# A change to a kernel

A Trainium2 kernel in raw Bass. Each change is traced through the code before it is run; then its result is given, and at the end why.

## The inputs

From the reference program:

~~~python
kernel_name = 'mk_dlrm_tower_d1_rec_r8_0800b3'
~~~

The reference program's inputs, by name, type and shape:

~~~text
r_dense_t: float32 [512, 256]
ids: int32 [512, 26]
tbl_0: float32 [1250, 64]
tbl_1: float32 [12500, 64]
tbl_2: float32 [12500, 64]
tbl_3: float32 [1250, 64]
tbl_4: float32 [1000, 64]
tbl_5: float32 [1000, 64]
tbl_6: float32 [12500, 64]
tbl_7: float32 [1250, 64]
tbl_8: float32 [1250, 64]
tbl_9: float32 [1250, 64]
tbl_10: float32 [1000, 64]
tbl_11: float32 [12500, 64]
tbl_12: float32 [1000, 64]
tbl_13: float32 [1000, 64]
tbl_14: float32 [1000, 64]
tbl_15: float32 [125000, 64]
tbl_16: float32 [1250, 64]
tbl_17: float32 [125000, 64]
tbl_18: float32 [1250, 64]
tbl_19: float32 [125000, 64]
tbl_20: float32 [12500, 64]
tbl_21: float32 [12500, 64]
tbl_22: float32 [1000, 64]
tbl_23: float32 [1000, 64]
tbl_24: float32 [12500, 64]
tbl_25: float32 [1000, 64]
W_top1: float32 [768, 512]
b_top1: float32 [512]
W_top2: float32 [512, 256]
b_top2: float32 [256]
W_top3: float32 [256, 1]
L0_rec_Wd: float32 [128, 256]
L0_rec_gd: float32 [128]
L0_rec_bd: float32 [128]
L0_rec_Ws: float32 [128, 64]
L0_rec_gs: float32 [128]
L0_rec_bs: float32 [128]
L0_rec_Wsi: float32 [32, 26]
L0_rec_gsi: float32 [32]
L0_rec_bsi: float32 [32]
L0_rec_Wl: float32 [512, 528]
L0_rec_gl: float32 [512]
L0_rec_bl: float32 [512]
~~~

## The kernel

This version passes the check below. Parts that the changes do not touch are left out, as marked.

~~~python
import numpy as np
import concourse.bass as bass
from concourse import mybir
from contextlib import ExitStack
BATCH = 512
N_SP = 26
D_SP = 64
E = 128
PROJ = 32
D_DENSE = 256
MAXD = 512
DIMS = 384
H1, H2 = 512, 256
EPS = 1e-5
P = 128
TILES = BATCH // P
HALF = P // 2
GROUPS = HALF * N_SP // P
CHUNKS = 4
EX = HALF // CHUNKS
SLOTS = 2 * EX // 4
COLS = EX * PROJ
LAST_OF = [((EX * (m + 1)) * N_SP - 1) // P for m in range(CHUNKS)]
PAIRS = [list(range(0 if m == 0 else LAST_OF[m - 1] + 1, LAST_OF[m] + 1)) for m in range(CHUNKS)]
NEEDS = [list(range(EX * m * N_SP // P, LAST_OF[m] + 1)) for m in range(CHUNKS)]
FIRST_EX = [P * g // N_SP for g in range(GROUPS)]
SPAN = max((P * g + P - 1) // N_SP - FIRST_EX[g] + 1 for g in range(GROUPS))
PAIR_CHUNKS = PROJ // 2 * PROJ // P
EXTRA = 2 + 2 * PROJ
GRAM = 2 + PROJ
DUP = PROJ // 2
ZB = 2 + (GRAM + DUP) * PROJ
def feature_pairs():
    k = 1 + np.arange(PAIR_CHUNKS)[:, None, None] * 4 + np.arange(4)[None, :, None]
    first = np.broadcast_to(np.arange(PROJ)[None, None, :], (PAIR_CHUNKS, 4, PROJ))
    return first.reshape(PAIR_CHUNKS, P), ((first + k) % PROJ).reshape(PAIR_CHUNKS, P), \
        np.broadcast_to(k, first.shape).reshape(PAIR_CHUNKS, P)
def example_order():
    order = np.zeros(P, np.int64)
    for b in range(P):
        half, m, i = b // HALF, b % HALF // EX, b % EX
        order[32 * (i % 4) + SLOTS * m + (EX // 4) * half + i // 4] = b
    return order
def dlrm_tower(nc, table, ids, setup_a, setup_b, w_pairs, w_dense_token, w_top1, w_top1_dense, w_top2, dense, w_dense, out):
    F32, BF16, I32 = mybir.dt.float32, mybir.dt.bfloat16, mybir.dt.int32
    ALU, ACT, AX = mybir.AluOpType, mybir.ActivationFunctionType, mybir.AxisListType
    HT = H1 // P
    ctx = ExitStack()
    with ctx:
        def sb(name, shape, dt=F32):
            return ctx.enter_context(nc.sbuf_tensor(name, shape, dt))
        def bank(name, cols=512):
            return ctx.enter_context(nc.psum_tensor(name, [P, cols], F32))
        def sem(name):
            return ctx.enter_context(nc.semaphore(name))
# ... lines 56 to 58 left out
        A = sb("setup_a_sb", [P, setup_a.shape[1]])
        B = sb("setup_b_sb", [P, setup_b.shape[1]])
        a_at, b_at = [0], [0]
        def part(of, at, n):
            at[0] += n
            return of[:, at[0] - n:at[0]]
# ... lines 65 to 77 left out
        gl = part(B, b_at, 3)
        bl = part(B, b_at, 3)
        b1 = part(B, b_at, HT)
# ... lines 81 to 86 left out
        ones = sb("ones", [P, P])
# ... lines 88 to 101 left out
        wx = sb("wx", [PROJ, MAXD])
        wf = sb("wf", [EXTRA, MAXD])
        m_sel = sb("m_sel", [P, PAIR_CHUNKS, EXTRA])
        m_tmp = sb("m_tmp", [P, PAIR_CHUNKS, EXTRA])
        m_x = sb("m_x", [PROJ, EXTRA])
        w1 = sb("w1", [P, 3, H1])
        w1_d = sb("w1_d", [P, 2, H1])
        w2 = sb("w2", [P, HT, H2])
        bias1 = sb("bias1", [P, HT])
        dn = sb("dn", [P, 2, BATCH])
        wd = sb("wd", [P, 2, E])
        xt = sb("xt", [P, BATCH])
        x_sq = sb("x_sq", [P, BATCH])
        x_std = sb("x_std", [P, BATCH])
        x_sum = sb("x_sum", [P, TILES])
        h1_dense = sb("h1_dense", [P, HT, BATCH])
        rows_t = sb("rows_t", [P, 4, P])
        prod = sb("prod", [P, 4, 2, D_SP])
        q_var = sb("q_var", [P, 4, 2])
# ... lines 121 to 145 left out
        p_g = bank("p_g")
        p_a = bank("p_a")
        p_b = bank("p_b")
        def sems(*names):
            return [ctx.enter_context(nc.semaphore(name)) for name in names]
        ids_in, a_in, b_in, wp_in, w1_in, w1_d_in, w2_in, dn_in = sems(
            "ids_in", "a_in", "b_in", "wp_in", "w1_in", "w1_d_in", "w2_in", "dn_in")
        ones_made, tok_ones_made, dve_step, idx_made = sems("ones_made", "tok_ones_made", "dve_step", "idx_made")
        ws_centred, col_sums, ws_ws, x_proj, x_var, x_squared, x_rooted, extra_done, sums_done, bias_done = sems(
            "ws_centred", "col_sums", "ws_ws", "x_proj", "x_var", "x_squared", "x_rooted", "extra_done", "sums_done",
            "bias_done")
        wsi_ready, wsc_ready, quad_ready, wd_ready, proj_ready, shift_ready, select_ready, x_ready = sems(
            "wsi_ready", "wsc_ready", "quad_ready", "wd_ready", "proj_ready", "shift_ready", "select_ready", "x_ready")
        dense_done, dense_out, pair_means, extra_mean, pairs_ready, wf_ready, bias_ready, top_ready = sems(
            "dense_done", "dense_out", "pair_means", "extra_mean", "pairs_ready", "wf_ready", "bias_ready", "top_ready")
        sums_out, = sems("sums_out")
        gathered = sems(*[f"gathered{m}" for m in range(CHUNKS)])
        rt_done, rt_out, q_done, prod_done, q_red, q_rooted, q_inverted, rows_scaled, mix_done, mix_out = sems(
            "rt_done", "rt_out", "q_done", "prod_done", "q_red", "q_rooted", "q_inverted", "rows_scaled",
            "mix_done", "mix_out")
        y_done, y_squared, y_red, y_rooted, y_inverted, tok_made, x_put, gram_done, gram_out = sems(
            "y_done", "y_squared", "y_red", "y_rooted", "y_inverted", "tok_made", "x_put", "gram_done", "gram_out")
        z_turned, zb_made, zt_done, zt_out, zc_done, zc_out, z_squared, z_summed, zvar_done, z_rooted = sems(
            "z_turned", "zb_made", "zt_done", "zt_out", "zc_done", "zc_out", "z_squared", "z_summed", "zvar_done",
            "z_rooted")
        z_inverted, h1_done, h1_scaled, h1_summed, h1_out, h2_done, h2_out, out_done, out_put, stored = sems(
            "z_inverted", "h1_done", "h1_scaled", "h1_summed", "h1_out", "h2_done", "h2_out", "out_done", "out_put",
            "stored")
        block = ctx.enter_context(nc.Block())
        def back(t, m, k):
            return (t, m - k) if k <= m else (t - 1, m - k + CHUNKS)
        def real(t, m=0):
            return not isinstance(t, int) or 0 <= t < TILES
        def n(t, m=0):
            return CHUNKS * t + m + 1
        def free_after(eng, sem, count):
            if not isinstance(count, int) or count > 0:
                eng.wait_ge(sem, count)
        def chunk_cols(g, m):
            lo = max(FIRST_EX[g], EX * m)
            hi = min((P * g + P - 1) // N_SP, EX * m + EX - 1) + 1
            return (lo - EX * m) * PROJ, (hi - EX * m) * PROJ, lo - FIRST_EX[g], hi - FIRST_EX[g]
        @block.sync
        def _(sp):
            sp.dma_start(ids_sb[:, :, :], ids).then_inc(ids_in, 16)
            sp.dma_start(A[:, :], setup_a).then_inc(a_in, 16)
            sp.dma_start(wd[:, :, :], w_dense).then_inc(dn_in, 16)
            sp.dma_start(dn[:, :, :], dense).then_inc(dn_in, 16)
            sp.dma_start(w1_d[:, :, :], w_top1_dense).then_inc(w1_d_in, 16)
            sp.dma_start(B[:, :], setup_b).then_inc(b_in, 16)
            sp.dma_start(wp[:, :, :], w_pairs).then_inc(wp_in, 16)
            sp.dma_start(wx[:, :], w_dense_token).then_inc(wp_in, 16)
            sp.wait_ge(gathered[0], 32 * len(PAIRS[0]))
            for k in range(3):
                sp.dma_start(w1[:, k, :], w_top1[:, k, :]).then_inc(w1_in, 16)
            for k in range(HT // 2):
                sp.dma_start(w2[:, 2 * k:2 * k + 2, :], w_top2[:, 2 * k:2 * k + 2, :]).then_inc(w2_in, 16)
            sp.wait_ge(out_put, TILES)
            sp.dma_start(out, y_sb[:, :]).then_inc(stored, 16)
            sp.wait_ge(stored, 16)
        @block.gpsimd
        def _(pool):
            pool.wait_ge(ids_in, 16)
            pool.tensor_tensor(idx[:, :, :], ids_sb[:, 0:TILES, :],
                               ids_sb[:, TILES:TILES + 1, :].broadcast_to([P, TILES, 2 * GROUPS]), ALU.add)\
                .then_inc(idx_made, 1)
            pool.wait_ge(idx_made, 1)
            for t in range(TILES):
                for m in range(CHUNKS):
                    if t:
                        pool.wait_ge(mix_done, n(t - 1, min(m + 1, CHUNKS - 1)))
                    for g in PAIRS[m]:
                        for half in range(2):
                            c = half * GROUPS + g
                            pool.indirect_dma_start(
                                out=rows[:, g, half, :], out_offset=None, in_=table,
                                in_offset=bass.IndirectOffsetOnAxis(ap=idx[:, t, c:c + 1], axis=0))\
                                .then_inc(gathered[m], 16)
        @block.tensor
        def _(pe):
            pe.wait_ge(ones_made, 1)
            pe.wait_ge(a_in, 16)
            pe.matmul(p_rt[:, 0:P], centre, ws2, start=True, stop=True)
            pe.matmul(p_rt[:, P:2 * P], ws2, centre, start=True, stop=True).then_inc(ws_centred, 1)
            pe.wait_ge(wsi_ready, 1)
            pe.matmul(p_q[0:9, 0:PROJ], ones[0:N_SP, 0:9], wsi_c[:, :], start=True, stop=True).then_inc(col_sums, 1)
            pe.wait_ge(wsc_ready, 1)
            pe.matmul(p_mix[:, 0:P], wsc[:, :], wsc[:, :], start=True, stop=True).then_inc(ws_ws, 1)
            pe.wait_ge(wd_ready, 1)
            pe.wait_ge(dn_in, 32)
            for k in range(2):
                mm = pe.matmul(p_a[:, :], wd[:, k, :], dn[:, k, :], start=(k == 0), stop=(k == 1))
            mm.then_inc(x_proj, 1)
            pe.wait_ge(x_squared, 1)
            pe.matmul(p_b[:, :], ones[:, :], x_sq[:, :], start=True, stop=True).then_inc(x_var, 1)
            def dense_share(h):
                at = {0: p_y[:, 0:BATCH], 1: p_y[:, BATCH:2 * BATCH], 2: p_g[:, :], 3: p_b[:, :]}[h]
                pe.wait_ge(w1_d_in, 16)
                if h == 3:
                    pe.wait_ge(x_rooted, 1)
                for k in range(2):
                    mm = pe.matmul(at, w1_d[:, k, h * P:(h + 1) * P], dn[:, k, :], start=(k == 0), stop=(k == 1))
                mm.then_inc(dense_done, 1)
            def extra_weights(chunks):
                pe.wait_ge(select_ready, 1)
                pe.wait_ge(dense_out, HT)
                for c in chunks:
                    pe.matmul(p_b[0:EXTRA, :], m_sel[:, c, :], wp[:, c, :], start=(c == 0), stop=False)
                if PAIR_CHUNKS - 1 in chunks:
                    pe.matmul(p_b[0:EXTRA, :], m_x[:, :], wx[:, :], start=False, stop=True).then_inc(extra_done, 1)
            def token_sums():
                pe.wait_ge(x_ready, TILES)
                for t in range(TILES):
                    mm = pe.matmul(p_a[:, t:t + 1], xt[:, t * P:(t + 1) * P], ones[:, 0:1], start=True, stop=True)
                mm.then_inc(sums_done, 1)
            def top_bias():
                pe.wait_ge(wf_ready, 1)
                pe.wait_ge(w1_in, 48)
                for h in range(HT):
                    for k in range(3):
                        mm = pe.matmul(p_b[:, h:h + 1], w1[:, k, h * P:(h + 1) * P], bl[:, k:k + 1],
                                       start=(k == 0), stop=(k == 2))
                mm.then_inc(bias_done, 1)
            def transpose_rows(t, m):
                pe.wait_ge(gathered[m], 32 * len(PAIRS[m]) * (t + 1))
                for i, g in enumerate(PAIRS[m]):
                    mm = pe.transpose(p_rt[:, i * P:(i + 1) * P],
                                      rows[:, g, :, :].rearrange("p h d -> p (h d)"), ident)
                mm.then_inc(rt_done, 1)
            def quad_rows(t, m):
                pe.wait_ge(rt_out, n(t, m))
                for i in range(len(PAIRS[m])):
                    mm = pe.matmul(p_q[:, i * P:(i + 1) * P], rows_t[:, i, :], quad[:, :], start=True, stop=True)
                mm.then_inc(q_done, 1)
            def mix_tables(t, m):
                pe.wait_ge(rows_scaled, n(t, m))
                for i, g in enumerate(NEEDS[m]):
                    lo, hi, j0, j1 = chunk_cols(g, m)
                    mm = pe.matmul(p_mix[:, lo:hi], rows[:, g, :, :].rearrange("p h d -> p (h d)"),
                                   proj[:, g, j0:j1, :], start=(i == 0), stop=(i == len(NEEDS[m]) - 1),
                                   skip_group_check=True)
                mm.then_inc(mix_done, 1)
            def widen(t, m):
                pe.wait_ge(mix_out, n(t, m))
                for half in range(2):
                    free_after(pe, tok_made, 2 * n(t, m) - 3 + half)
                    o = p_y[:, half * COLS:(half + 1) * COLS]
                    r = slice(half * D_SP, (half + 1) * D_SP)
                    pe.matmul(o, ws_g[r, :], mix[r, :], start=True, stop=False)
                    pe.matmul(o, shift_l[:, :], shift_r[:, :, :], start=False, stop=True).then_inc(y_done, 1)
            def token_products(t, m):
                pe.wait_ge(tok_made, 2 * n(t, m))
                pe.wait_ge(x_put, n(t, m))
                free_after(pe, gram_out, n(t, m) - 1)
                for b in range(2 * EX):
                    j, s = b % 4, (EX // 4) * (b // EX) + b % EX // 4
                    mm = pe.matmul(p_g[32 * j:32 * j + 32, s * GRAM:(s + 1) * GRAM], tok[:, m % 2, b, 2:GRAM],
                                   tok[:, m % 2, b, :], start=True, stop=True)
                mm.then_inc(gram_done, 1)
            def turn_features(t):
                pe.wait_ge(zb_made, t + 1)
                free_after(pe, out_put, t)
                pe.transpose(p_b[0:EXTRA, 0:P], zb[:, 0:EXTRA], ident)
                for c in range(PAIR_CHUNKS):
                    mm = pe.transpose(p_a[:, c * P:(c + 1) * P], zp[:, c * P:(c + 1) * P], ident)
                mm.then_inc(zt_done, 1)
            def interact(t):
                pe.wait_ge(zt_out, t + 1)
                for o in range(4):
                    for c in range(PAIR_CHUNKS):
                        pe.matmul(p_a[:, o * P:(o + 1) * P], wp[:, c, o * P:(o + 1) * P], zt[:, c, :],
                                  start=(c == 0), stop=False)
                    mm = pe.matmul(p_a[:, o * P:(o + 1) * P], wf[:, o * P:(o + 1) * P],
                                   zt[0:EXTRA, PAIR_CHUNKS, :], start=False, stop=True)
                mm.then_inc(zc_done, 1)
            def feature_variance(t):
                pe.wait_ge(z_summed, t + 1)
                pe.matmul(p_b[:, 0:P], ones[:, :], z_sum[:, :], start=True, stop=True).then_inc(zvar_done, 1)
            def top1(t):
                pe.wait_ge(zc_out, t + 1)
                for h in range(HT):
                    for k in range(3):
                        mm = pe.matmul(p_a[:, h * P:(h + 1) * P], w1[:, k, h * P:(h + 1) * P], zc[:, k, :],
                                       start=(k == 0), stop=(k == 2))
                mm.then_inc(h1_done, 1)
            def top2(t):
                pe.wait_ge(h1_out, t + 1)
                for o in range(H2 // P):
                    for k in range(HT):
                        mm = pe.matmul(p_b[:, o * P:(o + 1) * P], w2[:, k, o * P:(o + 1) * P], h1[:, k, :],
                                       start=(k == 0), stop=(k == HT - 1))
                mm.then_inc(h2_done, 1)
            def top3(t):
                pe.wait_ge(h2_out, t + 1)
                for k in range(H2 // P):
                    mm = pe.matmul(p_a[0:1, 0:P], w3[:, k:k + 1], h2[:, k, :], start=(k == 0), stop=(k == 1))
                mm.then_inc(out_done, 1)
            def step(t, m):
                before, third = back(t, m, 1), back(t, m, 3)
                if real(t):
                    transpose_rows(t, m)
                if m == 0 and isinstance(t, int) and t == 0:
                    dense_share(1)
                if m == 1 and real(t - 2):
                    feature_variance(t - 2)
                if real(*before):
                    mix_tables(*before)
                if m == 0 and real(t - 2):
                    interact(t - 2)
                if m == 2 and real(t - 2):
                    top2(t - 2)
                if real(t):
                    quad_rows(t, m)
                if m == 3 and real(t - 1):
                    turn_features(t - 1)
                if real(*third):
                    token_products(*third)
                if m == 1 and real(t - 2):
                    top1(t - 2)
                if m == 2 and real(t - 2):
                    top3(t - 2)
                if real(*before):
                    widen(*before)
            dense_share(0)
            pe.wait_ge(quad_ready, 1)
            pe.wait_ge(proj_ready, 1)
            step(0, 0)
            dense_share(2)
            dense_share(3)
            pe.wait_ge(dense_out, 2)
            pe.wait_ge(shift_ready, 1)
            step(0, 1)
            pe.wait_ge(proj_ready, 2)
            step(0, 2)
            extra_weights([0, 1])
            step(0, 3)
            extra_weights([2, 3])
            step(1, 0)
            token_sums()
            step(1, 1)
            top_bias()
            step(1, 2)
            pe.wait_ge(sums_out, 1)
            pe.wait_ge(bias_ready, 1)
            step(1, 3)
            pe.wait_ge(pairs_ready, PAIR_CHUNKS)
            pe.wait_ge(top_ready, 1)
            pe.wait_ge(w2_in, 32)
            with pe.Fori(2, TILES) as t:
                for m in range(CHUNKS):
                    step(t, m)
            for t in range(TILES, TILES + 2):
                for m in range(3 if t > TILES else CHUNKS):
                    step(t, m)
        @block.scalar
        def _(act):
            act.wait_ge(a_in, 16)
            act.activation(q_std[:, 0, 0:1], eps, ACT.Sqrt)
            act.wait_ge(x_proj, 1)
            act.activation(x_sq[:, :], p_a[:, :], ACT.Square, scale=float(E) ** -0.5).then_inc(x_squared, 1)
            act.wait_ge(x_var, 1)
            act.activation(x_std[:, :], p_b[:, :], ACT.Sqrt, bias=eps).then_inc(x_rooted, 1)
            def rows_out(t, m):
                act.wait_ge(rt_done, n(t, m))
                w = len(PAIRS[m]) * P
                act.activation(rows_t[:, 0:len(PAIRS[m]), :], p_rt[:, 0:w], ACT.Copy).then_inc(rt_out, 1)
            def mix_move(t, m):
                act.wait_ge(mix_done, n(t, m))
                act.activation(mix[:, :], p_mix[:, :], ACT.Copy).then_inc(mix_out, 1)
            def row_root(t, m):
                act.wait_ge(q_red, n(t, m))
                k = len(PAIRS[m])
                act.activation(q_std[:, 0:k, :], q_var[:, 0:k, :], ACT.Sqrt, bias=eps).then_inc(q_rooted, 1)
            def gram_move(t, m):
                if m == 0:
                    free_after(act, zb_made, t)
                act.wait_ge(gram_done, n(t, m))
                act.activation(grams[:, :, m * SLOTS:(m + 1) * SLOTS].rearrange("p c s -> p s c"),
                               p_g[:, 0:SLOTS * GRAM].rearrange("p (s c) -> p s c", c=GRAM),
                               ACT.Copy).then_inc(gram_out, 1)
            def put_dense_token(t, m):
                if isinstance(t, int):
                    act.wait_ge(x_ready, t + 1)
                src = xt[:, bass.ds(t * P, P)].rearrange("p (j s) -> p s j", j=4)[:, m * SLOTS:(m + 1) * SLOTS, :]
                act.activation(tok[:, m % 2, :, 0].rearrange("p (s j) -> p s j", j=4), src, ACT.Copy)\
                    .then_inc(x_put, 1)
            def square(t, m):
                for half in range(2):
                    act.wait_ge(y_done, 2 * n(t, m) - 1 + half)
                    act.activation(sq[:, half * COLS:(half + 1) * COLS], p_y[:, half * COLS:(half + 1) * COLS],
                                   ACT.Square, scale=float(PROJ) ** -0.5).then_inc(y_squared, 1)
            def token_root(t, m):
                act.wait_ge(y_red, 2 * n(t, m))
                act.activation(y_std[:, :], y_var[:, :], ACT.Sqrt, bias=eps).then_inc(y_rooted, 1)
            def dense_move(h):
                act.wait_ge(dense_done, h + 1)
                at = {0: p_y[:, 0:BATCH], 1: p_y[:, BATCH:2 * BATCH], 2: p_g[:, :], 3: p_b[:, :]}[h]
                act.activation(h1_dense[:, h, :], at, ACT.Copy).then_inc(dense_out, 1)
            def centre_extra():
                act.wait_ge(extra_mean, 1)
                act.activation(wf[:, :], p_b[0:EXTRA, :], ACT.Identity, bias=less_mean_x).then_inc(wf_ready, 1)
            def scale_pairs(c):
                act.wait_ge(pair_means, 1)
                act.wait_ge(extra_done, 1)
                act.activation(wp[:, c, :], wp[:, c, :], ACT.Identity, bias=less_mean[:, c:c + 1],
                               scale=aa[:, c:c + 1]).then_inc(pairs_ready, 1)
            def finish_top():
                act.wait_ge(bias_ready, 1)
                for h in range(HT):
                    act.activation(h1_dense[:, h, :], h1_dense[:, h, :], ACT.Identity, bias=bias1[:, h:h + 1])
                for k in range(3):
                    i = act.activation(w1[:, k, :], w1[:, k, :], ACT.Copy, scale=gl[:, k:k + 1])
                i.then_inc(top_ready, 1)
            def features_out(t):
                act.wait_ge(zt_done, t + 1)
                act.activation(zt[:, 0:PAIR_CHUNKS, :], p_a[:, :], ACT.Copy)
                act.activation(zt[0:EXTRA, PAIR_CHUNKS, :], p_b[0:EXTRA, 0:P], ACT.Copy).then_inc(zt_out, 1)
            def interactions_out(t):
                act.wait_ge(zc_done, t + 1)
                act.activation(zc[:, :, :], p_a[:, :], ACT.Copy).then_inc(zc_out, 1)
                act.wait_ge(zc_out, t + 1)
                act.activation(z_sq[:, :, :], zc[:, :, :], ACT.Square, scale=float(MAXD) ** -0.5).then_inc(z_squared, 1)
            def feature_root(t):
                act.wait_ge(zvar_done, t + 1)
                act.activation(z_std[:, :], p_b[:, 0:P], ACT.Sqrt, bias=eps).then_inc(z_rooted, 1)
            def relu1(t):
                act.wait_ge(h1_summed, t + 1)
                act.activation(h1[:, :, :], h1_pre[:, :, :], ACT.Relu).then_inc(h1_out, 1)
            def relu2(t):
                act.wait_ge(h2_done, t + 1)
                for o in range(H2 // P):
                    i = act.activation(h2[:, o, :], p_b[:, o * P:(o + 1) * P], ACT.Relu, bias=b2[:, o:o + 1])
                i.then_inc(h2_out, 1)
            def outputs(t):
                act.wait_ge(out_done, t + 1)
                act.activation(y_sb[:, bass.ds(t * P, P)], p_a[0:1, 0:P], ACT.Copy).then_inc(out_put, 1)
            def step(t, m):
                before, second, third = (back(t, m, k) for k in (1, 2, 3))
                if real(t):
                    rows_out(t, m)
                if m == 1 and real(t - 2):
                    feature_root(t - 2)
                if real(*second):
                    token_root(*second)
                if real(*before):
                    mix_move(*before)
                if m == 0 and real(t - 2):
                    interactions_out(t - 2)
                if m == 2 and real(t - 2):
                    relu2(t - 2)
                if m == 3 and real(t - 1):
                    features_out(t - 1)
                if real(t):
                    row_root(t, m)
                if real(*third):
                    gram_move(*third)
                if m == 2 and real(t - 2):
                    outputs(t - 2)
                if real(*before):
                    put_dense_token(*before)
                    square(*before)
                if m == 1 and real(t - 2):
                    relu1(t - 2)
            dense_move(0)
            step(0, 0)
            for h in range(1, HT):
                dense_move(h)
            for m in range(1, CHUNKS):
                step(0, m)
            step(1, 0)
            centre_extra()
            scale_pairs(0)
            scale_pairs(1)
            step(1, 1)
            scale_pairs(2)
            scale_pairs(3)
            step(1, 2)
            step(1, 3)
            finish_top()
            with act.Fori(2, TILES) as t:
                for m in range(CHUNKS):
                    step(t, m)
            for t in range(TILES, TILES + 2):
                for m in range(3 if t > TILES else CHUNKS):
                    step(t, m)
        @block.vector
        def _(dve):
            steps = [0]
            def done(i):
                steps[0] += 1
                i.then_inc(dve_step, 1)
                dve.wait_ge(dve_step, steps[0])
            dve.memset(ones[:, :], 1.0).then_inc(ones_made, 1)
            dve.memset(tok[:, :, :, 1], 1.0)
            done(dve.memset(zb[:, 1:2], 1.0))
# ... lines 541 to 543 left out
            done(dve.tensor_scalar(mean_t, mean_t, 1.0 / PROJ, None, ALU.mult))
            dve.tensor_scalar(wsi_c[:, :], wsi_t, mean_t, None, ALU.subtract).then_inc(wsi_ready, 1)
            dve.wait_ge(ws_centred, 1)
            dve.tensor_copy(wsc[:, :], p_rt[:, 0:P]).then_inc(wsc_ready, 1)
# ... lines 548 to 558 left out
            def make_proj(g0, g1):
                wide = [P, g1 - g0, SPAN, PROJ]
                dve.tensor_tensor(proj[:, g0:g1, :, :], wsi_rows[:, g0:g1, :].unsqueeze(2).broadcast_to(wide),
                                  own[:, g0:g1, :].unsqueeze(3).broadcast_to(wide), ALU.mult).then_inc(proj_ready, 1)
# ... lines 563 to 580 left out
            dve.tensor_copy(shift_r[:, :, :], split[:, 0, E:E + PROJ].unsqueeze(1).broadcast_to([9, EX, PROJ]))\
                .then_inc(shift_ready, 1)
            def dense_token(t):
                at = slice(t * P, (t + 1) * P)
                dve.wait_ge(x_rooted, 1)
                done(dve.reciprocal(xt[:, at], x_std[:, at]))
                done(dve.tensor_tensor(xt[:, at], xt[:, at], p_a[:, at], ALU.mult))
                dve.tensor_scalar(xt[:, at], xt[:, at], gd, bd, ALU.mult, ALU.add).then_inc(x_ready, 1)
            def selectors():
                dve.wait_ge(b_in, 16)
                dve.tensor_tensor(ac, gb[:, 0, :], gb[:, 3, :], ALU.mult)
                dve.tensor_tensor(ca, gb[:, 1, :], gb[:, 2, :], ALU.mult)
                dve.tensor_tensor(cc, gb[:, 2, :], gb[:, 3, :], ALU.mult)
                done(dve.tensor_tensor(aa, gb[:, 0, :], gb[:, 1, :], ALU.mult))
                wide = [P, PAIR_CHUNKS, EXTRA]
                done(dve.tensor_tensor(m_sel[:, :, :], hot[:, 0, :, :], ac.unsqueeze(2).broadcast_to(wide), ALU.mult))
                for w, s in ((1, ca), (2, cc)):
                    done(dve.tensor_tensor(m_tmp[:, :, :], hot[:, w, :, :], s.unsqueeze(2).broadcast_to(wide), ALU.mult))
                    done(dve.tensor_tensor(m_sel[:, :, :], m_sel[:, :, :], m_tmp[:, :, :], ALU.add))
                done(dve.tensor_scalar(m_x[:, :], hot_x[:, 0, :], gb_x[:, 0:1], None, ALU.mult))
                dve.wait_ge(wp_in, 32)
                dve.scalar_tensor_tensor(out=m_x[:, :], in0=hot_x[:, 1, :], scalar=gb_x[:, 1:2], in1=m_x[:, :],
                                         op0=ALU.mult, op1=ALU.add).then_inc(select_ready, 1)
            def pair_sums(chunks):
                for c in chunks:
                    i = dve.tensor_reduce(row_sum[:, c:c + 1], wp[:, c, :], AX.X, ALU.add)
                if PAIR_CHUNKS - 1 in chunks:
                    done(i)
                    dve.scalar_tensor_tensor(out=less_mean, in0=row_sum, scalar=-1.0 / MAXD, in1=aa, op0=ALU.mult,
                                             op1=ALU.mult).then_inc(pair_means, 1)
            def extra_sums():
                dve.wait_ge(extra_done, 1)
                done(dve.tensor_reduce(row_sum_x, p_b[0:EXTRA, :], AX.X, ALU.add))
                dve.tensor_scalar(less_mean_x, row_sum_x, -1.0 / MAXD, None, ALU.mult).then_inc(extra_mean, 1)
            def scale_rows(t, m):
                k, g0 = len(PAIRS[m]), PAIRS[m][0]
                here = rows[:, g0:g0 + k, :, :]
                dve.wait_ge(q_done, n(t, m))
                dve.tensor_tensor(prod[:, 0:k, :, :], p_q[:, 0:k * P].rearrange("p (g h d) -> p g h d", h=2, d=D_SP),
                                  here, ALU.mult).then_inc(prod_done, 1)
                dve.wait_ge(prod_done, n(t, m))
                dve.tensor_reduce(q_var[:, 0:k, :], prod[:, 0:k, :, :], AX.X, ALU.add).then_inc(q_red, 1)
                dve.wait_ge(q_rooted, n(t, m))
                dve.reciprocal(q_inv[:, 0:k, :], q_std[:, 0:k, :]).then_inc(q_inverted, 1)
                dve.wait_ge(q_inverted, n(t, m))
                dve.tensor_tensor(here, here, q_inv[:, 0:k, :].unsqueeze(3).broadcast_to([P, k, 2, D_SP]),
                                  ALU.mult).then_inc(rows_scaled, 1)
            def token_variance(t, m):
                for half in range(2):
                    dve.wait_ge(y_squared, 2 * n(t, m) - 1 + half)
                    dve.tensor_reduce(y_var[:, half * EX:(half + 1) * EX],
                                      sq[:, half * COLS:(half + 1) * COLS].rearrange("p (b q) -> p b q", q=PROJ),
                                      AX.X, ALU.add).then_inc(y_red, 1)
            def make_tokens(t, m):
                dve.wait_ge(y_rooted, n(t, m))
                dve.reciprocal(y_inv[:, :], y_std[:, :]).then_inc(y_inverted, 1)
                dve.wait_ge(y_inverted, n(t, m))
                free_after(dve, gram_done, n(t, m) - 2)
                for half in range(2):
                    b = slice(half * EX, (half + 1) * EX)
                    dve.tensor_tensor(tok[:, m % 2, b, 2:GRAM],
                                      p_y[:, half * COLS:(half + 1) * COLS].rearrange("p (b q) -> p b q", q=PROJ),
                                      y_inv[:, b].unsqueeze(2).broadcast_to([P, EX, PROJ]), ALU.mult)\
                        .then_inc(tok_made, 1)
            def features(t):
                dve.wait_ge(gram_out, n(t, CHUNKS - 1))
                free_after(dve, zt_done, t)
                dve.transpose(zb[:, 2:2 + GRAM * PROJ], grams[:, :, :].rearrange("p c s -> p (c s)"))\
                    .then_inc(z_turned, 1)
                dve.wait_ge(z_turned, 2 * t + 1)
                dve.tensor_copy(zb[:, 0:1], x_sum[:, bass.ds(t, 1)])
                at = 2 + GRAM * PROJ
                dve.tensor_copy(zb[:, at:at + DUP * PROJ], zb[:, 2 + 2 * PROJ:2 + (2 + DUP) * PROJ])\
                    .then_inc(z_turned, 1)
                dve.wait_ge(z_turned, 2 * t + 2)
                base = zb[:, EXTRA + PROJ:EXTRA + PROJ + 1]
                diagonals = bass.AP(base.tensor, base.offset, [base.ap[0], [PROJ, PROJ // 2], [PROJ + 1, PROJ]])
                dve.tensor_copy(zp[:, :].rearrange("p (k q) -> p k q", q=PROJ), diagonals).then_inc(zb_made, 1)
            def sum_squares(t):
                dve.wait_ge(z_squared, t + 1)
                dve.tensor_reduce(z_sum[:, :], z_sq[:, :, :].rearrange("p o b -> p b o"), AX.X, ALU.add)\
                    .then_inc(z_summed, 1)
            def invert_deviation(t):
                dve.wait_ge(z_rooted, t + 1)
                dve.reciprocal(z_inv[:, :], z_std[:, :]).then_inc(z_inverted, 1)
            def first_layer(t):
                dve.wait_ge(z_inverted, t + 1)
                dve.wait_ge(h1_done, t + 1)
                free_after(dve, h1_out, t)
                dve.tensor_tensor(h1_pre[:, :, :], p_a[:, :].rearrange("p (h b) -> p h b", h=HT),
                                  z_inv[:, :].unsqueeze(1).broadcast_to([P, HT, P]), ALU.mult).then_inc(h1_scaled, 1)
                dve.wait_ge(h1_scaled, t + 1)
                dve.tensor_tensor(h1_pre[:, :, :], h1_pre[:, :, :], h1_dense[:, :, bass.ds(t * P, P)], ALU.add)\
                    .then_inc(h1_summed, 1)
            def step(t, m):
                before, second = (back(t, m, k) for k in (1, 2))
                if real(*second):
                    make_tokens(*second)
                if m == 1 and real(t - 2):
                    invert_deviation(t - 2)
                if real(t):
                    scale_rows(t, m)
                if m == 0 and real(t - 2):
                    sum_squares(t - 2)
                if m == 1 and real(t - 2):
                    first_layer(t - 2)
                if m == 2 and real(t - 1):
                    features(t - 1)
                if real(*before):
                    token_variance(*before)
            dve.wait_ge(b_in, 16)
            dense_token(0)
            step(0, 0)
            make_proj(LAST_OF[0] + 1, GROUPS)
            step(0, 1)
            selectors()
            step(0, 2)
            dense_token(1)
            pair_sums([0, 1])
            step(0, 3)
            dense_token(2)
            dense_token(3)
            pair_sums([2, 3])
            step(1, 0)
            extra_sums()
            step(1, 1)
            dve.wait_ge(sums_done, 1)
            dve.tensor_copy(x_sum[:, :], p_a[:, 0:TILES]).then_inc(sums_out, 1)
            step(1, 2)
            dve.wait_ge(bias_done, 1)
            dve.tensor_tensor(bias1[:, :], p_b[:, 0:HT], b1, ALU.add).then_inc(bias_ready, 1)
            step(1, 3)
            dve.wait_ge(top_ready, 1)
            with dve.Fori(2, TILES) as t:
                for m in range(CHUNKS):
                    step(t, m)
            for t in range(TILES, TILES + 2):
                for m in range(2 if t > TILES else CHUNKS):
                    step(t, m)
def kernel(**inputs):
    import concourse.bacc as bacc
    from concourse.bass_utils import run_bass_kernel_spmd
# ... lines 723 to 726 left out
    def cols(*parts):
        out = []
        for p in parts:
            p = np.asarray(p, np.float32).reshape(p.shape[0], -1)
            out.append(np.concatenate([p, np.zeros((P - p.shape[0], p.shape[1]), np.float32)]))
        return np.ascontiguousarray(np.concatenate(out, axis=1))
    def halves(v, k):
        return v.reshape(k, P).T
    flat = np.arange(GROUPS * P).reshape(GROUPS, P)
    of_table, of_example = flat % N_SP, flat // N_SP
    offsets = np.tile(starts[of_table].T, (1, 2))
# ... lines 738 to 772 left out
    w1 = x["W_top1"]
    w1, w1_dense = (w.reshape(-1, P, H1).transpose(1, 0, 2) for w in (w1[:DIMS], w1[MAXD:]))
# ... lines 775 to 782 left out
    args = [nc.dram_tensor(k, v.shape, mybir.dt.from_np(v.dtype), kind="ExternalInput").ap()
            for k, v in arrays.items()]
    out = nc.dram_tensor("out_y", (1, BATCH), mybir.dt.float32, kind="ExternalOutput").ap()
# ... lines 786 to 792 left out
~~~

## The check

Each version is built for the chip and then run in the instruction-level simulator with its race detector on. The run must end, and the outputs must be finite and agree with the reference within bounds. A version can fail by a data race, a semaphore race, a deadlock, NaN or inf, wrong values, a read of memory that it has not written, or a refusal by the build. The simulator fills memory that was never written with NaN and refuses most reads of bytes that still belong to an earlier tile.

## Change 1, to the kernel above

~~~diff
--- before.py
+++ after.py
@@ -13,6 +13,7 @@
 H1, H2 = 512, 256
 EPS = 1e-5
 P = 128
+WAKE = 10
 TILES = BATCH // P
 HALF = P // 2
 GROUPS = HALF * N_SP // P
@@ -108,6 +109,7 @@
         w1_d = sb("w1_d", [P, 2, H1])
         w2 = sb("w2", [P, HT, H2])
         bias1 = sb("bias1", [P, HT])
+        bias_row = sb("bias_row", [1, H1])
         dn = sb("dn", [P, 2, BATCH])
         wd = sb("wd", [P, 2, E])
         xt = sb("xt", [P, BATCH])
@@ -158,7 +160,8 @@
             "wsi_ready", "wsc_ready", "quad_ready", "wd_ready", "proj_ready", "shift_ready", "select_ready", "x_ready")
         dense_done, dense_out, pair_means, extra_mean, pairs_ready, wf_ready, bias_ready, top_ready = sems(
             "dense_done", "dense_out", "pair_means", "extra_mean", "pairs_ready", "wf_ready", "bias_ready", "top_ready")
-        sums_out, = sems("sums_out")
+        sums_out, bias_out, bias_turned = sems("sums_out", "bias_out", "bias_turned")
+        share_ready, = sems("share_ready")
         gathered = sems(*[f"gathered{m}" for m in range(CHUNKS)])
         rt_done, rt_out, q_done, prod_done, q_red, q_rooted, q_inverted, rows_scaled, mix_done, mix_out = sems(
             "rt_done", "rt_out", "q_done", "prod_done", "q_red", "q_rooted", "q_inverted", "rows_scaled",
@@ -224,6 +227,8 @@
         @block.tensor
         def _(pe):
             pe.wait_ge(ones_made, 1)
+            for _ in range(WAKE):
+                pe.matmul(p_b[:, 0:P], ones[:, :], ones[:, :], start=True, stop=True)
             pe.wait_ge(a_in, 16)
             pe.matmul(p_rt[:, 0:P], centre, ws2, start=True, stop=True)
             pe.matmul(p_rt[:, P:2 * P], ws2, centre, start=True, stop=True).then_inc(ws_centred, 1)
@@ -248,7 +253,8 @@
                 mm.then_inc(dense_done, 1)
             def extra_weights(chunks):
                 pe.wait_ge(select_ready, 1)
-                pe.wait_ge(dense_out, HT)
+                pe.wait_ge(bias_ready, 1)
+                pe.wait_ge(wp_in, 32)
                 for c in chunks:
                     pe.matmul(p_b[0:EXTRA, :], m_sel[:, c, :], wp[:, c, :], start=(c == 0), stop=False)
                 if PAIR_CHUNKS - 1 in chunks:
@@ -259,13 +265,18 @@
                     mm = pe.matmul(p_a[:, t:t + 1], xt[:, t * P:(t + 1) * P], ones[:, 0:1], start=True, stop=True)
                 mm.then_inc(sums_done, 1)
             def top_bias():
-                pe.wait_ge(wf_ready, 1)
+                pe.wait_ge(dense_out, HT)
+                pe.wait_ge(b_in, 16)
                 pe.wait_ge(w1_in, 48)
+                for k in range(3):
+                    mm = pe.matmul(p_b[0:1, :], bl[:, k:k + 1], w1[:, k, :], start=(k == 0), stop=(k == 2))
+                mm.then_inc(bias_done, 1)
+            def turn_bias():
+                pe.wait_ge(bias_out, 1)
                 for h in range(HT):
-                    for k in range(3):
-                        mm = pe.matmul(p_b[:, h:h + 1], w1[:, k, h * P:(h + 1) * P], bl[:, k:k + 1],
-                                       start=(k == 0), stop=(k == 2))
-                mm.then_inc(bias_done, 1)
+                    mm = pe.matmul(p_b[:, h:h + 1], bias_row[:, h * P:(h + 1) * P], ones[0:1, 0:1],
+                                   start=True, stop=True)
+                mm.then_inc(bias_turned, 1)
             def transpose_rows(t, m):
                 pe.wait_ge(gathered[m], 32 * len(PAIRS[m]) * (t + 1))
                 for i, g in enumerate(PAIRS[m]):
@@ -345,7 +356,7 @@
                 if real(t):
                     transpose_rows(t, m)
                 if m == 0 and isinstance(t, int) and t == 0:
-                    dense_share(1)
+                    dense_share(2)
                 if m == 1 and real(t - 2):
                     feature_variance(t - 2)
                 if real(*before):
@@ -369,27 +380,28 @@
             dense_share(0)
             pe.wait_ge(quad_ready, 1)
             pe.wait_ge(proj_ready, 1)
+            dense_share(1)
             step(0, 0)
-            dense_share(2)
             dense_share(3)
             pe.wait_ge(dense_out, 2)
             pe.wait_ge(shift_ready, 1)
             step(0, 1)
+            top_bias()
             pe.wait_ge(proj_ready, 2)
             step(0, 2)
+            turn_bias()
             extra_weights([0, 1])
             step(0, 3)
             extra_weights([2, 3])
             step(1, 0)
             token_sums()
             step(1, 1)
-            top_bias()
             step(1, 2)
             pe.wait_ge(sums_out, 1)
-            pe.wait_ge(bias_ready, 1)
+            pe.wait_ge(wf_ready, 1)
             step(1, 3)
             pe.wait_ge(pairs_ready, PAIR_CHUNKS)
-            pe.wait_ge(top_ready, 1)
+            pe.wait_ge(top_ready, 3)
             pe.wait_ge(w2_in, 32)
             with pe.Fori(2, TILES) as t:
                 for m in range(CHUNKS):
@@ -449,13 +461,17 @@
                 act.wait_ge(extra_done, 1)
                 act.activation(wp[:, c, :], wp[:, c, :], ACT.Identity, bias=less_mean[:, c:c + 1],
                                scale=aa[:, c:c + 1]).then_inc(pairs_ready, 1)
-            def finish_top():
+            def bias_move():
+                act.wait_ge(bias_done, 1)
+                act.activation(bias_row[:, :], p_b[0:1, :], ACT.Copy).then_inc(bias_out, 1)
+            def add_bias(blocks):
                 act.wait_ge(bias_ready, 1)
-                for h in range(HT):
-                    act.activation(h1_dense[:, h, :], h1_dense[:, h, :], ACT.Identity, bias=bias1[:, h:h + 1])
-                for k in range(3):
-                    i = act.activation(w1[:, k, :], w1[:, k, :], ACT.Copy, scale=gl[:, k:k + 1])
-                i.then_inc(top_ready, 1)
+                for h in blocks:
+                    act.activation(h1_dense[:, h, :], h1_dense[:, h, :], ACT.Identity, bias=bias1[:, h:h + 1])\
+                        .then_inc(share_ready, 1)
+            def scale_top(k):
+                act.wait_ge(bias_done, 1)
+                act.activation(w1[:, k, :], w1[:, k, :], ACT.Copy, scale=gl[:, k:k + 1]).then_inc(top_ready, 1)
             def features_out(t):
                 act.wait_ge(zt_done, t + 1)
                 act.activation(zt[:, 0:PAIR_CHUNKS, :], p_a[:, :], ACT.Copy)
@@ -479,7 +495,7 @@
             def outputs(t):
                 act.wait_ge(out_done, t + 1)
                 act.activation(y_sb[:, bass.ds(t * P, P)], p_a[0:1, 0:P], ACT.Copy).then_inc(out_put, 1)
-            def step(t, m):
+            def step(t, m, between=None):
                 before, second, third = (back(t, m, k) for k in (1, 2, 3))
                 if real(t):
                     rows_out(t, m)
@@ -501,27 +517,31 @@
                     gram_move(*third)
                 if m == 2 and real(t - 2):
                     outputs(t - 2)
+                if between:
+                    between()
                 if real(*before):
                     put_dense_token(*before)
                     square(*before)
                 if m == 1 and real(t - 2):
                     relu1(t - 2)
             dense_move(0)
+            dense_move(1)
             step(0, 0)
-            for h in range(1, HT):
-                dense_move(h)
-            for m in range(1, CHUNKS):
-                step(0, m)
-            step(1, 0)
+            dense_move(2)
+            dense_move(3)
+            step(0, 1)
+            bias_move()
+            step(0, 2)
+            step(0, 3, lambda: add_bias([0, 1]))
+            step(1, 0, lambda: add_bias([2, 3]))
+            step(1, 1, lambda: scale_top(0))
             centre_extra()
             scale_pairs(0)
+            step(1, 2, lambda: scale_top(1))
             scale_pairs(1)
-            step(1, 1)
+            step(1, 3, lambda: scale_top(2))
             scale_pairs(2)
             scale_pairs(3)
-            step(1, 2)
-            step(1, 3)
-            finish_top()
             with act.Fori(2, TILES) as t:
                 for m in range(CHUNKS):
                     step(t, m)
@@ -598,10 +618,10 @@
                     done(dve.tensor_tensor(m_tmp[:, :, :], hot[:, w, :, :], s.unsqueeze(2).broadcast_to(wide), ALU.mult))
                     done(dve.tensor_tensor(m_sel[:, :, :], m_sel[:, :, :], m_tmp[:, :, :], ALU.add))
                 done(dve.tensor_scalar(m_x[:, :], hot_x[:, 0, :], gb_x[:, 0:1], None, ALU.mult))
-                dve.wait_ge(wp_in, 32)
                 dve.scalar_tensor_tensor(out=m_x[:, :], in0=hot_x[:, 1, :], scalar=gb_x[:, 1:2], in1=m_x[:, :],
                                          op0=ALU.mult, op1=ALU.add).then_inc(select_ready, 1)
             def pair_sums(chunks):
+                dve.wait_ge(wp_in, 32)
                 for c in chunks:
                     i = dve.tensor_reduce(row_sum[:, c:c + 1], wp[:, c, :], AX.X, ALU.add)
                 if PAIR_CHUNKS - 1 in chunks:
@@ -612,6 +632,9 @@
                 dve.wait_ge(extra_done, 1)
                 done(dve.tensor_reduce(row_sum_x, p_b[0:EXTRA, :], AX.X, ALU.add))
                 dve.tensor_scalar(less_mean_x, row_sum_x, -1.0 / MAXD, None, ALU.mult).then_inc(extra_mean, 1)
+            def finish_bias():
+                dve.wait_ge(bias_turned, 1)
+                dve.tensor_tensor(bias1[:, :], p_b[:, 0:HT], b1, ALU.add).then_inc(bias_ready, 1)
             def scale_rows(t, m):
                 k, g0 = len(PAIRS[m]), PAIRS[m][0]
                 here = rows[:, g0:g0 + k, :, :]
@@ -643,6 +666,10 @@
                                       y_inv[:, b].unsqueeze(2).broadcast_to([P, EX, PROJ]), ALU.mult)\
                         .then_inc(tok_made, 1)
             def features(t):
+                if isinstance(t, int) and t == 0:
+                    dve.wait_ge(sums_done, 1)
+                    dve.tensor_copy(x_sum[:, :], p_a[:, 0:TILES]).then_inc(sums_out, 1)
+                    dve.wait_ge(sums_out, 1)
                 dve.wait_ge(gram_out, n(t, CHUNKS - 1))
                 free_after(dve, zt_done, t)
                 dve.transpose(zb[:, 2:2 + GRAM * PROJ], grams[:, :, :].rearrange("p c s -> p (c s)"))\
@@ -672,7 +699,7 @@
                 dve.wait_ge(h1_scaled, t + 1)
                 dve.tensor_tensor(h1_pre[:, :, :], h1_pre[:, :, :], h1_dense[:, :, bass.ds(t * P, P)], ALU.add)\
                     .then_inc(h1_summed, 1)
-            def step(t, m):
+            def step(t, m, between=None):
                 before, second = (back(t, m, k) for k in (1, 2))
                 if real(*second):
                     make_tokens(*second)
@@ -686,31 +713,25 @@
                     first_layer(t - 2)
                 if m == 2 and real(t - 1):
                     features(t - 1)
+                if between:
+                    between()
                 if real(*before):
                     token_variance(*before)
             dve.wait_ge(b_in, 16)
             dense_token(0)
+            selectors()
             step(0, 0)
             make_proj(LAST_OF[0] + 1, GROUPS)
-            step(0, 1)
-            selectors()
-            step(0, 2)
-            dense_token(1)
+            step(0, 1, lambda: dense_token(1))
+            step(0, 2, lambda: finish_bias())
             pair_sums([0, 1])
-            step(0, 3)
-            dense_token(2)
-            dense_token(3)
+            step(0, 3, lambda: dense_token(2))
             pair_sums([2, 3])
-            step(1, 0)
-            extra_sums()
-            step(1, 1)
-            dve.wait_ge(sums_done, 1)
-            dve.tensor_copy(x_sum[:, :], p_a[:, 0:TILES]).then_inc(sums_out, 1)
+            step(1, 0, lambda: dense_token(3))
+            step(1, 1, lambda: extra_sums())
             step(1, 2)
-            dve.wait_ge(bias_done, 1)
-            dve.tensor_tensor(bias1[:, :], p_b[:, 0:HT], b1, ALU.add).then_inc(bias_ready, 1)
             step(1, 3)
-            dve.wait_ge(top_ready, 1)
+            dve.wait_ge(share_ready, HT)
             with dve.Fori(2, TILES) as t:
                 for m in range(CHUNKS):
                     step(t, m)
~~~

### Trace

1. The hunks in order.
 - `WAKE = 10`: a constant.
 - `bias_row` [1, H1]: 2 KiB of new SBUF.
 - Semaphores `bias_out`, `bias_turned`, `share_ready` added.
 - PE: ten matmuls of `ones` into `p_b[:, 0:P]` before `a_in`.
 - `extra_weights`: waits `bias_ready` and `wp_in` 32 in place of `dense_out`.
 - `top_bias` becomes a [1, 512] row in `p_b`; `turn_bias` makes columns `p_b[:, 0:4]`.
 - PE order: `dense_share(1)` before `step(0, 0)`, share 2 inside it, share 3 after; the bias work moves to tile 0; final waits are `wf_ready` and `top_ready` 3.
 - ACT: `finish_top` splits into `add_bias`, `scale_top`; `bias_move` is new; `between` hook; new order.
 - DVE: `wp_in` moves to `pair_sums`; `finish_bias`; the `x_sum` copy moves into `features(0)`; `between` hook; new order; the wait on `top_ready` becomes `share_ready` HT.

2. Wake matmuls. `pe.wait_ge(ones_made, 1)` precedes them, so `ones` [128,128] is written. They write 128 columns of `p_b`. The next writer of `p_b` is the `x_var` matmul with `start=True`, also on PE, and the Trainium skill's TensorE page says matmuls start and complete in program order. The first reader of `p_b` is ACT after `x_var`. Nobody else touches that bank earlier in the printed lines.

3. Dense shares. The PE order of h is 0, 1, 2 (inside step(0,0)), 3, matching `act.wait_ge(dense_done, h + 1)` for moves 0, 1, then 2, 3. Could ACT block on `dense_move(1)` before `step(0, 0)`? PE reaches share 1 after `quad_ready` and `proj_ready`, which DVE makes in setup. Part of that setup is left out; the only ACT products available by then, `x_squared` and `x_rooted`, precede `dense_move(0)`, so ACT owes nothing further. `p_y` is overwritten by `widen(0,0)` in step(0,1), after `dense_out` 2. `p_g` is first overwritten by `token_products(0,0)` in step(0,3); `top_bias` has waited `dense_out` 4 by then. Share 3 still waits `x_rooted`.

4. Bias row. The operands are `bl[:, k:k+1]` (128x1) and `w1[:, k, :]` (128x512), giving 1x512 fp32, one bank. `bl` is a part of B, guarded by the new `b_in` wait; `w1` by `w1_in` 48, the full total of its three DMAs. `dense_out` HT orders ACT's share-3 read of `p_b` before it. The sum over k and partitions is the vector that the four column products gave.
 `bias_move` waits `bias_done` and copies `p_b[0:1, :]` to `bias_row`. `turn_bias` waits `bias_out`; lhsT is [1,128], rhs `ones[0:1, 0:1]`, output [128,1] at column h. Both operands start at partition 0. Each column is a single start/stop product, so clearing the bank's bits loses no partial sum. `finish_bias` waits `bias_turned` and adds `b1`, as before.

5. Bank `p_b` afterwards. `extra_weights` waits `bias_ready`, so DVE's read has ended. Its accumulation is split over step(0,3), where PE writes `p_mix`, `p_q`, `p_rt`, `p_g`, `p_y` only, `turn_features(-1)` not being real. `extra_sums` reads after `extra_done`; `centre_extra` after `extra_mean`. The next writer is `turn_features(0)` in step(1,3), after `pe.wait_ge(wf_ready, 1)`. No two engines meet in that bank.

6. Does the early bias work close a cycle? ACT holds at `bias_move` between step(0,1) and step(0,2); it needs PE through step(0,1) and `top_bias`. PE step(0,1) needs `mix_out` 1 from ACT step(0,1), and `dense_out` 4 precedes that. `w1_in` comes from SP after `gathered[0]`, which depends on the pool alone for tile 0.
 DVE holds at `finish_bias` inside step(0,2), before `token_variance(0,1)`. It needs PE through step(0,2). There, `widen(0,1)` waits `tok_made` 1 and 2 (2*2-3+half), made by `make_tokens(0,0)` at the head of DVE step(0,2). `quad_rows(0,2)` needs `rt_out` 3 and `widen` needs `mix_out` 2, both in ACT step(0,2). `token_root(0,0)` there needs `y_red` 2, from DVE step(0,1). Nothing needs `token_variance(0,1)` until ACT step(0,3). The chain advances.

7. `add_bias([0, 1])` in ACT step(0,3) waits `bias_ready`, produced in DVE step(0,2). The in-place read of `h1_dense` follows ACT's own earlier write: that write's `dense_out` 4 was awaited by PE, leading through `bias_done`, `bias_out`, `bias_turned` to `bias_ready`. So completion is established by semaphores. DVE's first read is `first_layer(0)` in the loop, after `share_ready` 4, which is two blocks plus two.

8. `scale_top(k)` rewrites `w1`, read by `top_bias`. It waits `bias_done`, carried by the last matmul; in-order completion covers the others. `gl` lies in B, known loaded through PE's `b_in`. PE waits `top_ready` 3 before `top1(0)` in the loop, and the three calls lie in steps (1,1), (1,2), (1,3).

9. `selectors` without `wp_in`: its last instruction uses `hot_x`, `gb_x`, `m_x`, and the line before reads the same `hot_x` and `gb_x`; none is `wp`. The readers of `wp` are now guarded separately: PE by `wp_in` 32, DVE in `pair_sums`. `scale_pairs` writes `wp` after `pair_means` and `extra_done`, covering both readers. `done` counts follow emission order, lambdas included, and none is inside a loop.

10. `x_ready` in the runtime loop: `put_dense_token` skips its wait when t is a register, and at t=2 it reads xt tiles 1 and 2. Is `x_ready` 4 ordered with ACT? `token_sums` on PE waits `x_ready` TILES before step(1,1), and ACT waits `rt_done` of (1,1) thereafter. For int tiles, tile 1 needs `x_ready` 2, made in DVE step(0,1).
 `dense_token(3)` sits in DVE step(1,0) after `scale_rows(1,0)`, which needs PE step(1,0) only; PE then waits at `token_sums`. No circle.

11. `x_sum`: `features(0)` runs at t=1, m=2, with integer 0. It waits `sums_done` (PE, before step(1,1)), copies `p_a[:, 0:4]`, then waits `sums_out` before reading `x_sum`. PE waits `sums_out` after step(1,2) and before `turn_features(0)` writes `p_a`. `gram_out` 4 comes from `gram_move(0,3)` in ACT step(1,2), ahead of its hook.
 ACT reaches that step past `centre_extra`, whose `extra_mean` DVE issues in step(1,1). That step needs ACT only through `row_root(1,1)` and `token_root(0,3)`, both in ACT step(1,1) and earlier.

12. Tail of tile 1: PE needs `pairs_ready` 4 and `top_ready` 3. ACT's `features_out(0)` in step(1,3) needs PE step(1,3), which only needed `wf_ready` and `sums_out`. Then `scale_pairs(2)`, `scale_pairs(3)` finish and the loop opens.

13. Weighing. The 2 KiB growth is small and the full SBUF total cannot be formed from the printed lines. Each semaphore added has one incrementing engine, in order. The riskiest new access is the reuse of `p_b` for row, columns and extra weights in quick succession; it is closed by `pe.wait_ge(bias_out, 1)` and `pe.wait_ge(bias_ready, 1)`. The second is the held `finish_bias`, closed by `make_tokens(0,0)` preceding it. The forecast is a pass.

Verdict before the run: it passes the check (chance of passing: 89 in 100).

### Result

The version passed the check.

## Why change 1 passed

A near version deadlocked:

~~~text
DeadlockException: Deadlock detected!
simulate(): machine quiescent with 28 timeline(s) still parked — deadlock:
  core 0 I-1451: parked on SemWait { wait: SyncWait { sync_type: semaphore, id: 133, ant_name: Some("extra_mean"), wait_mode: sem_ge_imm, wait_value: Some(1), wait_reg: None }, receive_overhead_ns: 8 }
  core 0 I-1909: parked on SemWait { wait: SyncWait { sync_type: semaphore, id: 159, ant_name: Some("y_rooted"), wait_mode: sem_ge_imm, wait_value: Some(4), wait_reg: None }, receive_overhead_ns: 7 }
[cut]
~~~

From that version to this one:

~~~diff
--- before.py
+++ after.py
@@ -535,6 +535,6 @@
             step(0, 3, lambda: add_bias([0, 1]))
             step(1, 0, lambda: add_bias([2, 3]))
+            step(1, 1, lambda: scale_top(0))
             centre_extra()
-            step(1, 1, lambda: scale_top(0))
             scale_pairs(0)
             step(1, 2, lambda: scale_top(1))
~~~

The weakest point is where ACT's `centre_extra()` sits among its steps. `centre_extra` waits `extra_mean` 1. DVE raises it in `extra_sums()`, now run as the hook of `step(1, 1, lambda: extra_sums())`.

That hook comes after `make_tokens` for (0,3), which waits `y_rooted` n(0,3) = 4, and after `scale_rows(1, 1)`, which waits `q_rooted` 6. ACT raises both in its own step(1,1), in `token_root` for (0,3) and `row_root(1, 1)`. So ACT must run `step(1, 1, lambda: scale_top(0))` before `centre_extra()`, and the passing version does. Inside that step, `token_root` for (0,3) needs `y_red` 8, which DVE finishes in step(1,0), so the chain moves.

The near version called `centre_extra()` first. ACT parked on `extra_mean` 1 and DVE on `y_rooted` 4, each holding the increment the other needed. The message prints exactly those two waits. It does not name the engines; the code does. The remaining parked timelines are cut, and are likely consequences.

The rule comes from the code: each engine meets its waits in program order, so an increment placed behind a wait cannot serve that wait.

On a chip. No chip run of this version is shown, and a pass in the simulator leaves that open.

The trace in hindsight. The forecast was right. Step 11 decided it: it places `extra_mean` in DVE step(1,1) and finds its needs from ACT, `row_root(1,1)` and `token_root(0,3)`, inside ACT step(1,1), ahead of `centre_extra`.

Step 10 is false in "which needs PE step(1,0) only": `scale_rows(1, 0)` also waits `q_rooted` 5 from ACT, and the `make_tokens` before it waits `y_rooted` 3.

Step 12 is false in "which only needed `wf_ready` and `sums_out`": up to `turn_features(0)`, PE step(1,3) also waits `gathered[3]`, `rows_scaled` 7, `rt_out` 8 and `zb_made` 1.

Step 11's "That step needs ACT only through" holds for the direct waits ahead of the hook, not for the whole step: DVE step(1,1) ends in `token_variance` for (1,0), which waits `y_squared` 9 and 10 from `square` in ACT step(1,1).

None of these omitted waits closes a cycle. Step 3 rested partly on left-out setup, and the space sum was not formed; the pass settles both for the simulator. Step 13 did not rank the `centre_extra` order among the risks.

To carry over. When work is moved into a hook inside another engine's pipeline step, list every wait ahead of the hook in that step, and check that the engine waiting for the hook's result has already issued every increment that it owes them, directly or through another engine.
